# A change to a kernel

A Trainium2 kernel in raw Bass. Each change is traced through the code before it is run; then its result is given, and at the end why.

## The inputs

The reference program's inputs, by name, type and shape:

~~~text
x: float32 [128, 128, 128]
adj: float32 [128, 128, 128]
nodemask: float32 [128, 128]
L0_gnn_alpha: float32 [1]
L0_gnn_W: float32 [128, 128]
L0_gnn_b: float32 [128]
L1_gnn_weight: float32 [5, 128, 128]
L1_gnn_w_ih: float32 [384, 128]
L1_gnn_w_hh: float32 [384, 128]
L1_gnn_b_ih: float32 [384]
L1_gnn_b_hh: float32 [384]
~~~

## The kernel

This version passes the check below. Parts that the changes do not touch are left out, as marked.

~~~python
from contextlib import ExitStack
import concourse.bass as bass
from concourse import mybir
P = 128
QUADS = 4
BATCH = 4
COLS = BATCH * P
MESSAGE_SCALE = 1024.0
EPS = 1e-5
F32 = mybir.dt.float32
F32R = mybir.dt.float32r
F16 = mybir.dt.float16
ALU = mybir.AluOpType
ACT = mybir.ActivationFunctionType
AX_X = mybir.AxisListType.X
def resnorm_graph_kernel(nc, x, adj, nodemask, alpha, w0, b0, weight, w_ih, w_hh, b_ih, b_hh, out):
    GRAPHS, NODES, FEATS = x.shape
    LAYERS = weight.shape[0]
    GATES = w_ih.shape[0] // FEATS
    assert NODES == P and FEATS == P and GRAPHS == P and GATES == 3
    NQ = GRAPHS // BATCH
    GROUPS = NQ // QUADS
    STEPS = LAYERS * QUADS
    assert GROUPS * QUADS == NQ and GROUPS % 2 == 0 and LAYERS == 5
    x_v = x.rearrange("(m b) n f -> m n b f", b=BATCH)
    adj_v = adj.rearrange("(m b) i j -> m i b j", b=BATCH)
    out_v = out.rearrange("(m b) n f -> m n b f", b=BATCH)
    with ExitStack() as ctx:
        def sb(name, shape, dt=F32):
            return ctx.enter_context(nc.sbuf_tensor(name, shape, dt))
        def sem(name):
            return ctx.enter_context(nc.semaphore(name))
        ident = sb("ident", [P, P])
# ... lines 34 to 39 left out
        alpha_col = sb("alpha_col", [P, 1])
        b0_rows = sb("b0_rows", [P, P])
# ... lines 42 to 45 left out
        w_hh_hi = sb("w_hh_hi", [P, GATES * P], F32R)
        w_hh_lo = sb("w_hh_lo", [P, GATES * P], F32R)
        msg_hi = sb("msg_hi", [P, LAYERS, GATES * P], F32R)
        msg_lo = sb("msg_lo", [P, LAYERS, GATES * P], F32R)
# ... lines 50 to 77 stand in the diff
        z_gate = sb("z_gate", [P, COLS])
        cand = sb("cand", [P, COLS])
        n_gate = sb("n_gate", [P, 2, COLS])
# ... lines 81 to 90 stand in the diff
        bias_zeroed = sem("bias_zeroed")
        consts_set = sem("consts_set")
        ident_set = sem("ident_set")
        first_in = sem("first_in")
# ... lines 95 to 99 left out
        weights_turned = sem("weights_turned")
        turned_set = sem("turned_set")
        w_hh_hi_set = sem("w_hh_hi_set")
        w_hh_lo_set = sem("w_hh_lo_set")
# ... lines 104 to 111 stand in the diff
        d_inv_done = sem("d_inv_done")
        xd_done = sem("xd_done")
        adjT_mm = sem("adjT_mm")
        normT_done = sem("normT_done")
        conv_mm = sem("conv_mm")
        convT_done = sem("convT_done")
        lin_mm = sem("lin_mm")
        y0_done = sem("y0_done")
        s0_done = sem("s0_done")
        mv0_done = sem("mv0_done")
        ve0_done = sem("ve0_done")
# ... lines 123 to 131 stand in the diff
        r_mm = sem("r_mm")
        hn_mm = sem("hn_mm")
        in_mm = sem("in_mm")
        z_mm = sem("z_mm")
# ... lines 136 to 138 left out
        cand_done = sem("cand_done")
        n_done = sem("n_done")
        diff_done = sem("diff_done")
        zdiff_done = sem("zdiff_done")
# ... lines 143 to 149 stand in the diff
        ve1_done = sem("ve1_done")
        rstd1_done = sem("rstd1_done")
        shift1_done = sem("shift1_done")
        out_done = sem("out_done")
        stored = [sem(f"stored{q}") for q in range(QUADS)]
        block = ctx.enter_context(nc.Block())
        def quad_cols(b):
            return slice(b * P, (b + 1) * P)
        def by_graph(ap):
            return ap.rearrange("p (b c) -> p b c", b=BATCH)
        def wait(engine, semaphore, count):
            if not isinstance(count, int) or count > 0:
                engine.wait_ge(semaphore, count)
        def over_groups(engine, group):
            group(-1, 1, False, False, True)
            group(0, 0, False, True, True)
            with engine.Fori(0, (GROUPS - 2) // 2) as i:
                group(2 * i + 1, 1, True, True, True)
                group(2 * i + 2, 0, True, True, True)
            group(GROUPS - 1, 1, True, True, False)
# ... lines 170 to 181 stand in the diff
        def adjT_bank(here):
            return ps_a if here else ps_in
# ... lines 184 to 215 stand in the diff
        def _(pe):
            pe.wait_ge(ident_set, 2)
            pe.wait_ge(first_in, 16 * 4)
# ... lines 219 to 225 stand in the diff
                turns += [(ps_hn, GATES, weight_in[:, LAYERS - 1, :])]
                turns += [(ps_agg, l, weight_in[:, l, :]) for l in range(LAYERS - 1)]
# ... lines 228 to 233 stand in the diff
                for l, bank in enumerate(MSG_BANKS):
                    nc.tensor.matmul(bank[:, 0:GATES * P], weightT[:, l, :], w_ihT[:], start=True, stop=True)\
                        .then_inc(msg_mm, 1)
            def product(bank, weights, moving, start, stop):
# ... lines 238 to 241 left out
            def group(g, par, before, here, after):
                for s in range(STEPS):
                    n = STEPS * g + s
                    q, l = s % QUADS, s // QUADS
                    s1, s2 = s + 1, s + 2
                    state = (h_hi[:, q, :], h_lo[:, q, :])
                    msgs = (agg_hi[:, s % 2, :], agg_lo[:, s % 2, :])
                    def w_state(gate):
# ... lines 250 to 256 stand in the diff
                            pe.wait_ge(msg_lo_set, LAYERS)
                        wait(pe, h_hi_done, n + 1)
                        wait(pe, h_lo_done, n + 1)
                        wait(pe, r_done, n)
                        product(ps_r, w_state(0), state, True, False)
                        wait(pe, agg_hi_done, n + 1)
                        wait(pe, agg_lo_done, n + 1)
                        product(ps_r, w_msgs(0), msgs, False, True).then_inc(r_mm, 1)
                    if here:
# ... lines 266 to 280 stand in the diff
                    if after and k is not None:
                        m = QUADS * (g + 1) + k
                        wait(pe, xd_done, m + 1)
                        wait(pe, normT_done, m + 1)
                        wait(pe, convT_done, m)
# ... lines 286 to 293 stand in the diff
                        product(ps_in, w_msgs(2), msgs, True, True).then_inc(in_mm, 1)
                    q2, l2 = s2 % QUADS, s2 % STEPS // QUADS
                    g2 = g + s2 // STEPS
                    if l2 == 0 and (before if s2 < STEPS else here):
                        wait(pe, h_done, n + 2 - QUADS + 1)
                        wait(pe, w_done, QUADS * (g2 - 1) + q2)
                        wait(pe, convT_done, QUADS * (g2 + 1) if there(s2, before, here, after) else NQ)
# ... lines 301 to 326 stand in the diff
                        wait(pe, z_done, n)
                        product(ps_z, w_state(1), state, True, False)
                        product(ps_z, w_msgs(1), msgs, False, True).then_inc(z_mm, 1)
                    k = next_at(s, LINEAR, here)
                    if after and k is not None:
                        wait(pe, convT_done, QUADS * (g + 1) + k + 1)
                        wait(pe, y0_done, QUADS * (g + 1) + k)
                        if first_group(before, True) and k == 0:
                            pe.wait_ge(misc_set, 1)
                        for b in range(BATCH):
                            last = nc.tensor.matmul(ps_a[:, quad_cols(b)], convT[:, quad_cols(b)], w0T,
                                                    start=True, stop=True)
                        last.then_inc(lin_mm, 1)
            over_groups(pe, group)
        @block.scalar
        def _(act):
            act.dma_start(w0_in[:], w0).then_inc(first_in, 16)
            act.dma_start(mask_in[:], nodemask).then_inc(first_in, 16)
            act.wait_ge(bias_zeroed, 1)
            act.dma_start(bias_in[0:GATES, :], b_ih.rearrange("(g c) -> g c", g=GATES)).then_inc(first_in, 16)
            act.dma_start(bias_in[GATES:2 * GATES, :], b_hh.rearrange("(g c) -> g c", g=GATES)).then_inc(first_in, 16)
# ... lines 348 to 354 stand in the diff
                nc.scalar.activation(weightT[:, 0:LAYERS - 1, :].rearrange("p l d -> p (l d)"), ps_agg[:],
                                     ACT.Copy).then_inc(turned_set, 1)
# ... lines 357 to 362 stand in the diff
                                         scale=1.0 / MESSAGE_SCALE).then_inc(msg_hi_set, 1)
            def group(g, par, before, here, after):
                for s in range(STEPS):
                    n = STEPS * g + s
                    s2, s1 = s + 2, s + 1
                    q2, l2 = s2 % QUADS, s2 % STEPS // QUADS
                    par2 = (par + s2 // STEPS) % 2
                    k0 = next_at(s, NORMED, here) if after else None
                    k1 = last_at(s, LAST_NORMED, here) if before else None
                    def normed(graphs):
                        last0 = last1 = None
                        for b in graphs:
# ... lines 375 to 389 stand in the diff
                    if there(s - 1, before, here, after):
                        wait(act, z_mm, n)
                        wait(act, zdiff_done, n - 1)
                        nc.scalar.activation(z_gate[:], ps_z[:], ACT.Sigmoid, bias=bias_rz[:, 1:2]).then_inc(z_done, 1)
                    if there(s1, before, here, after):
                        if s1 % STEPS // QUADS == 0:
                            wait(act, h0_done, QUADS * (g + s1 // STEPS) + s1 % QUADS + 1)
                        else:
# ... lines 398 to 411 stand in the diff
                        wait(act, conv_mm, m + 1)
                        wait(act, lin_mm, m)
                        nc.scalar.activation(convT[:], ps_b[:], ACT.Copy).then_inc(convT_done, 1)
                    normed(range(BATCH // 2))
                    if here:
                        wait(act, cand_done, n + 1)
# ... lines 418 to 436 stand in the diff
                    if k1 is not None:
                        last1.then_inc(out_done, 1)
            over_groups(act, group)
        @block.vector
        def _(dve):
            dve.wait_ge(misc_turned, 1)
            nc.vector.tensor_copy(miscT[:].rearrange("p i c -> p (i c)"), ps_z[:, 0:3 * P]).then_inc(misc_set, 1)
            dve.wait_ge(misc_set, 1)
# ... lines 445 to 454 stand in the diff
                                                   msg_hi[:, l, :].bitcast(F32), ALU.mult, ALU.subtract)\
                        .then_inc(msg_lo_set, 1)
            def norm_stats(src, stats, mv, mv_sem):
                for b in range(BATCH):
                    nc.vector.bn_stats(stats[:, b, :], src[:, quad_cols(b)])
                dve.drain()
                for b in range(BATCH):
                    last = nc.vector.bn_aggr(mv[:, b, :], stats[:, b, :])
                last.then_inc(mv_sem, 1)
            def group(g, par, before, here, after):
                for s in range(STEPS):
                    n = STEPS * g + s
                    s2, s1 = s + 2, s + 1
# ... lines 468 to 487 stand in the diff
                        wait(dve, n_done, n)
                        nc.vector.scalar_tensor_tensor(cand[:], ps_hn[:], biasT[:, 5:6], r_gate[:], ALU.add, ALU.mult)\
                            .then_inc(rh_done, 1)
                        wait(dve, rh_done, n + 1)
                        wait(dve, in_mm, n + 1)
                        nc.vector.tensor_tensor(cand[:], ps_in[:], cand[:], ALU.add).then_inc(cand_done, 1)
                    if there(s1, before, here, after):
                        wait(dve, agg_hi_done, n + 2)
                        nc.vector.tensor_tensor(agg_lo[:, s1 % 2, :], ps_agg[:], agg_hi[:, s1 % 2, :].bitcast(F32),
                                                ALU.subtract).then_inc(agg_lo_done, 1)
                    if there(s - 1, before, here, after):
# ... lines 499 to 509 stand in the diff
                        if before and s2 >= STEPS:
                            for q in [0] if q2 == 0 else range(1, QUADS):
                                dve.wait_ge(stored[q], 16 * g)
                        for b in range(BATCH):
                            last = nc.vector.scalar_tensor_tensor(
# ... lines 515 to 568 stand in the diff
            nc.gpsimd.memset(bias_in[:], 0.0).then_inc(bias_zeroed, 1)
            nc.gpsimd.memset(ident[:], 0.0).then_inc(ident_set, 1)
            pool.wait_ge(ident_set, 1)
            nc.gpsimd.affine_select(out=ident[:], in_=ident[:], compare_op=ALU.not_equal, fill=1.0, base=0,
                                    pattern=[[-1, P]], channel_multiplier=1).then_inc(ident_set, 1)
            pool.dma_start(alpha_col[:], alpha.rearrange("(a n) -> a n", a=1).to_broadcast([P, 1]))\
                .then_inc(scalars_in, 16)
            pool.dma_start(b0_rows[:], b0.rearrange("(a n) -> a n", a=1).to_broadcast([P, P])).then_inc(scalars_in, 16)
# ... lines 577 to 588 stand in the diff
                    n = STEPS * g + s
                    s1 = s + 1
                    if there(s - 1, before, here, after):
                        wait(pool, n_done, n)
                        wait(pool, h_done, n - 1)
                        nc.gpsimd.tensor_tensor(diff[:], h[:, (s - 1) % QUADS, :], n_gate[:, (s - 1) % 2, :],
                                                ALU.subtract).then_inc(diff_done, 1)
                        wait(pool, diff_done, n)
                        wait(pool, z_done, n)
                        nc.gpsimd.tensor_tensor(diff[:], diff[:], z_gate[:], ALU.mult).then_inc(zdiff_done, 1)
                    if there(s1, before, here, after):
# ... lines 600 to 631 stand in the diff
def kernel(**inputs):
    import numpy as _np
    import concourse.bacc as _bacc
    from concourse import mybir as _mybir
# ... lines 636 to 647 left out
~~~

## The check

Each version is built for the chip and then run in the instruction-level simulator with its race detector on. The run must end, and the outputs must be finite and agree with the reference within bounds. A version can fail by a data race, a semaphore race, a deadlock, NaN or inf, wrong values, a read of memory that it has not written, or a refusal by the build. The simulator fills memory that was never written with NaN and refuses most reads of bytes that still belong to an earlier tile.

## Change 1, to the kernel above

~~~diff
--- before.py
+++ after.py
@@ -50,28 +50,28 @@
         bias_rz = sb("bias_rz", [P, 2])
         eps_tile = sb("eps_tile", [P, BATCH])
         minus_half = sb("minus_half", [P, BATCH])
-        adj_raw = sb("adj_raw", [P, 2, COLS])
-        x_raw = sb("x_raw", [P, 2, COLS])
+        adj_raw = sb("adj_raw", [P, QUADS, COLS])
+        x_raw = sb("x_raw", [P, QUADS, COLS])
         deg_sum = sb("deg_sum", [P, BATCH])
         deg = sb("deg", [P, BATCH])
-        d_inv = sb("d_inv", [P, 2, BATCH])
-        xd = sb("xd", [P, COLS])
-        normT = sb("normT", [P, COLS])
+        d_inv = sb("d_inv", [P, QUADS, BATCH])
+        xd = sb("xd", [P, 2, COLS])
+        normT = sb("normT", [P, 2, COLS])
         convT = sb("convT", [P, COLS])
         y0 = sb("y0", [P, COLS])
-        s0 = sb("s0", [P, 2, COLS])
+        s0 = sb("s0", [P, QUADS, COLS])
         adj01 = sb("adj01", [P, 2, QUADS, COLS], F16)
         x1 = sb("x1", [P, 2, QUADS, COLS])
         stats0 = sb("stats0", [P, BATCH, 6])
-        mv0 = sb("mv0", [P, 2, BATCH, 2])
-        ve0 = sb("ve0", [P, 2, BATCH])
-        rstd0 = sb("rstd0", [P, 2, BATCH])
-        shift0 = sb("shift0", [P, 2, BATCH])
+        mv0 = sb("mv0", [P, QUADS, BATCH, 2])
+        ve0 = sb("ve0", [P, QUADS, BATCH])
+        rstd0 = sb("rstd0", [P, QUADS, BATCH])
+        shift0 = sb("shift0", [P, QUADS, BATCH])
         h = sb("h", [P, QUADS, COLS])
         h_hi = sb("h_hi", [P, QUADS, COLS], F32R)
         h_lo = sb("h_lo", [P, QUADS, COLS], F32R)
-        nat_hi = sb("nat_hi", [P, 2, COLS], F16)
-        nat_lo = sb("nat_lo", [P, 2, COLS], F16)
+        turned = sb("turned", [P, 2, 2, COLS], F16)
+        nat = sb("nat", [P, 2, 2, COLS], F16)
         agg_hi = sb("agg_hi", [P, 2, COLS], F32R)
         agg_lo = sb("agg_lo", [P, 2, COLS], F32R)
         r_gate = sb("r_gate", [P, COLS])
@@ -81,10 +81,10 @@
         diff = sb("diff", [P, COLS])
         w = sb("w", [P, QUADS, COLS])
         stats1 = sb("stats1", [P, BATCH, 6])
-        mv1 = sb("mv1", [P, 2, BATCH, 2])
-        ve1 = sb("ve1", [P, 2, BATCH])
-        rstd1 = sb("rstd1", [P, 2, BATCH])
-        shift1 = sb("shift1", [P, 2, BATCH])
+        mv1 = sb("mv1", [P, QUADS, BATCH, 2])
+        ve1 = sb("ve1", [P, QUADS, BATCH])
+        rstd1 = sb("rstd1", [P, QUADS, BATCH])
+        shift1 = sb("shift1", [P, QUADS, BATCH])
         names = ("ps_t", "ps_agg", "ps_r", "ps_z", "ps_in", "ps_hn", "ps_a", "ps_b")
         ps_t, ps_agg, ps_r, ps_z, ps_in, ps_hn, ps_a, ps_b = (
             ctx.enter_context(nc.psum_tensor(name, [P, COLS], F32)) for name in names)
@@ -104,8 +104,8 @@
         msg_mm = sem("msg_mm")
         msg_hi_set = sem("msg_hi_set")
         msg_lo_set = sem("msg_lo_set")
-        adj_in = [sem(f"adj_in{i}") for i in range(2)]
-        x_in = [sem(f"x_in{i}") for i in range(2)]
+        adj_in = [sem(f"adj_in{q}") for q in range(QUADS)]
+        x_in = [sem(f"x_in{q}") for q in range(QUADS)]
         deg_sum_done = sem("deg_sum_done")
         deg_done = sem("deg_done")
         adj01_done = sem("adj01_done")
@@ -123,9 +123,9 @@
         rstd0_done = sem("rstd0_done")
         shift0_done = sem("shift0_done")
         x1_done = sem("x1_done")
-        turn_mm = sem("turn_mm")
-        nat_hi_done = sem("nat_hi_done")
-        nat_lo_done = sem("nat_lo_done")
+        turned_hi_done = sem("turned_hi_done")
+        turned_lo_done = sem("turned_lo_done")
+        nat_in = [sem(f"nat_in{i}") for i in range(2)]
         agg_mm = sem("agg_mm")
         agg_hi_done = sem("agg_hi_done")
         agg_lo_done = sem("agg_lo_done")
@@ -143,7 +143,10 @@
         h_done = sem("h_done")
         h_hi_done = sem("h_hi_done")
         h_lo_done = sem("h_lo_done")
+        first_turn_mm = sem("first_turn_mm")
         h0_done = sem("h0_done")
+        nat0_hi_done = sem("nat0_hi_done")
+        nat0_lo_done = sem("nat0_lo_done")
         last_turn_mm = sem("last_turn_mm")
         w_done = sem("w_done")
         mv1_done = sem("mv1_done")
@@ -170,12 +173,20 @@
             group(GROUPS, 0, True, False, False)
         def there(s, before, here, after):
             return before if s < 0 else here if s < STEPS else after
+        def turned_count(g, s):
+            s, g = s % STEPS, g + s // STEPS
+            return (STEPS - QUADS) * g + s - QUADS + 1
+        def nat_count(g, s):
+            s, g = s % STEPS, g + s // STEPS
+            return 16 * ((STEPS - QUADS) // 2 * g + (s - QUADS) // 2 + 1)
         def quad_at(s, phase, pace):
             k, rest = divmod(s - phase, pace)
             return k if rest == 0 and 0 <= k < QUADS else None
         DEGREE, SCALE, SPREAD, LINEAR, RESIDUAL, STATS, RSTD, NORMED = range(8)
+        FIRST_L0 = STEPS - QUADS - NORMED
+        TURN_SLOT, MESSAGE_SLOT = FIRST_L0 + 3, FIRST_L0 + 6
         def next_at(s, phase, here):
-            return quad_at(s, phase, QUADS if here else 2)
+            return quad_at(s, phase, QUADS) if here else quad_at(s, phase + FIRST_L0, 1)
         LAST_STATS, LAST_RSTD, LAST_NORMED = 2, 3, 4
         def last_at(s, phase, here):
             return quad_at(s, phase, QUADS) if here else quad_at(s, phase - LAST_STATS, 1)
@@ -184,32 +195,35 @@
         MSG_BANKS = (ps_z, ps_t, ps_r, ps_agg, ps_hn)
         def first_group(before, here):
             return not before and here
-        def setup_slot(s, before, here):
-            return not before and not here and s == 3
+        def setup_slot(s, slot, before, here):
+            return not before and not here and s == slot
         @block.sync
         def _(sp):
-            def load(m, even_odd):
-                wait(sp, adjT_mm, m - 1)
-                wait(sp, adj01_done, m - 1)
-                sp.dma_start(by_graph(adj_raw[:, even_odd, :]), adj_v[m]).then_inc(adj_in[even_odd], 16)
-                wait(sp, s0_done, m - 1)
-                sp.dma_start(by_graph(x_raw[:, even_odd, :]), x_v[m]).then_inc(x_in[even_odd], 16)
-            def store(m, q):
-                wait(sp, out_done, m + 1)
-                sp.dma_start(out_v[m], by_graph(w[:, q, :])).then_inc(stored[q], 16)
-            behind = 2 * QUADS + 1
-            for m in range(behind):
-                load(m, m % 2)
-            rounds = (NQ - behind) // QUADS
-            with sp.Fori(0, rounds) as i:
-                for k in range(QUADS):
-                    load(QUADS * i + behind + k, (behind + k) % 2)
-                    store(QUADS * i + k, k)
-            for m in range(behind + rounds * QUADS, NQ):
-                load(m, m % 2)
-                store(m - behind, (m - behind) % QUADS)
-            for m in range(NQ - behind, NQ):
-                store(m, m % QUADS)
+            def load(m, k):
+                wait(sp, adjT_mm, m - QUADS + 1)
+                wait(sp, adj01_done, m - QUADS + 1)
+                sp.dma_start(by_graph(adj_raw[:, k, :]), adj_v[m]).then_inc(adj_in[k], 16)
+                wait(sp, s0_done, m - QUADS + 1)
+                sp.dma_start(by_graph(x_raw[:, k, :]), x_v[m]).then_inc(x_in[k], 16)
+            def group(g, par, before, here, after, more):
+                for s in range(STEPS):
+                    k = last_at(s, LAST_NORMED + 1, here)
+                    if before and k is not None:
+                        m = QUADS * (g - 1) + k
+                        wait(sp, out_done, m + 1)
+                        sp.dma_start(out_v[m], by_graph(w[:, k, :])).then_inc(stored[k], 16)
+                    k = next_at(s, RESIDUAL + 1, here)
+                    if more and k is not None:
+                        load(QUADS * (g + 2) + k, k)
+            for k in range(QUADS):
+                load(k, k)
+            group(-1, 1, False, False, True, True)
+            group(0, 0, False, True, True, True)
+            with sp.Fori(0, (GROUPS - 4) // 2) as i:
+                group(2 * i + 1, 1, True, True, True, True)
+                group(2 * i + 2, 0, True, True, True, True)
+            for g in range(GROUPS - 3, GROUPS + 1):
+                group(g, g % 2, True, g < GROUPS, g < GROUPS - 1, g < GROUPS - 2)
             for q in range(QUADS):
                 sp.wait_ge(stored[q], 16 * GROUPS)
         @block.tensor
@@ -219,7 +233,7 @@
             for i, a in enumerate((w0_in, mask_in, bias_in)):
                 last = nc.tensor.transpose(ps_z[:, quad_cols(i)], a[:], ident[:])
             last.then_inc(misc_turned, 1)
-            def message_weights():
+            def turn_weights():
                 pe.wait_ge(weights_in, 16 * 3)
                 turns = [(ps_r, g, w_ih_in[:, g, :]) for g in range(GATES)]
                 turns += [(ps_hn, g, w_hh_in[:, g, :]) for g in range(GATES)]
@@ -228,6 +242,7 @@
                 for bank, i, a in turns:
                     last = nc.tensor.transpose(bank[:, quad_cols(i)], a, ident[:])
                 last.then_inc(weights_turned, 1)
+            def message_weights():
                 pe.wait_ge(misc_set, 1)
                 pe.wait_ge(turned_set, 3)
                 pe.wait_ge(w_hh_lo_set, 1)
@@ -250,7 +265,9 @@
                         return w_hh_hi[:, quad_cols(gate)], w_hh_lo[:, quad_cols(gate)]
                     def w_msgs(gate):
                         return msg_hi[:, l, quad_cols(gate)], msg_lo[:, l, quad_cols(gate)]
-                    if setup_slot(s, before, here):
+                    if setup_slot(s, TURN_SLOT, before, here):
+                        turn_weights()
+                    if setup_slot(s, MESSAGE_SLOT, before, here):
                         message_weights()
                     if here:
                         if first_group(before, here) and s == 0:
@@ -266,15 +283,18 @@
                         wait(pe, rh_done, n)
                         product(ps_hn, w_state(2), state, True, True).then_inc(hn_mm, 1)
                     if there(s1, before, here, after):
-                        wait(pe, nat_hi_done, n + 2)
-                        wait(pe, nat_lo_done, n + 2)
+                        if s1 % STEPS < QUADS:
+                            wait(pe, nat0_hi_done, QUADS * (g + s1 // STEPS) + s1 % STEPS + 1)
+                            wait(pe, nat0_lo_done, QUADS * (g + s1 // STEPS) + s1 % STEPS + 1)
+                        else:
+                            pe.wait_ge(nat_in[s1 % 2], nat_count(g, s1))
                         wait(pe, adj01_done, QUADS * (g + s1 // STEPS) + s1 % QUADS + 1)
                         wait(pe, agg_lo_done, n + 1)
                         for b in range(BATCH):
                             edges = adj01[:, (par + s1 // STEPS) % 2, s1 % QUADS, quad_cols(b)]
-                            nc.tensor.matmul(ps_agg[:, quad_cols(b)], nat_lo[:, s1 % 2, quad_cols(b)], edges,
+                            nc.tensor.matmul(ps_agg[:, quad_cols(b)], nat[:, s1 % 2, 1, quad_cols(b)], edges,
                                              start=True, stop=False)
-                            last = nc.tensor.matmul(ps_agg[:, quad_cols(b)], nat_hi[:, s1 % 2, quad_cols(b)], edges,
+                            last = nc.tensor.matmul(ps_agg[:, quad_cols(b)], nat[:, s1 % 2, 0, quad_cols(b)], edges,
                                                     start=False, stop=True)
                         last.then_inc(agg_mm, 1)
                     k = next_at(s, LINEAR, here)
@@ -286,8 +306,8 @@
                         if before:
                             wait(pe, w_done, QUADS * g)
                         for b in range(BATCH):
-                            last = nc.tensor.matmul(ps_b[:, quad_cols(b)], xd[:, quad_cols(b)],
-                                                    normT[:, quad_cols(b)], start=True, stop=True)
+                            last = nc.tensor.matmul(ps_b[:, quad_cols(b)], xd[:, k % 2, quad_cols(b)],
+                                                    normT[:, k % 2, quad_cols(b)], start=True, stop=True)
                         last.then_inc(conv_mm, 1)
                     if here:
                         wait(pe, cand_done, n)
@@ -301,26 +321,21 @@
                         for b in range(BATCH):
                             last = nc.tensor.transpose(ps_b[:, quad_cols(b)], h[:, q2, quad_cols(b)], ident[:])
                         last.then_inc(last_turn_mm, 1)
-                    if there(s2, before, here, after):
-                        if l2 == 0:
-                            wait(pe, x1_done, QUADS * g2 + q2 + 1)
-                        else:
-                            wait(pe, h_done, n + 2 - QUADS + 1)
-                        if s1 % STEPS // QUADS == 0:
-                            wait(pe, h0_done, QUADS * (g + s1 // STEPS) + s1 % QUADS + 1)
-                        else:
-                            wait(pe, nat_lo_done, n + 2)
-                        for b in range(BATCH):
-                            a = x1[:, (par + s2 // STEPS) % 2, q2, quad_cols(b)] if l2 == 0 else h[:, q2, quad_cols(b)]
-                            last = nc.tensor.transpose(ps_t[:, quad_cols(b)], a, ident[:])
-                        last.then_inc(turn_mm, 1)
+                    if l2 == 0 and there(s2, before, here, after):
+                        m = QUADS * g2 + q2
+                        wait(pe, x1_done, m + 1)
+                        wait(pe, h0_done, m)
+                        for b in range(BATCH):
+                            last = nc.tensor.transpose(ps_t[:, quad_cols(b)],
+                                                       x1[:, (par + s2 // STEPS) % 2, q2, quad_cols(b)], ident[:])
+                        last.then_inc(first_turn_mm, 1)
                     k = next_at(s, SCALE, here)
                     if after and k is not None:
                         m = QUADS * (g + 1) + k
-                        pe.wait_ge(adj_in[k % 2], 16 * (2 * (g + 1) + k // 2 + 1))
+                        pe.wait_ge(adj_in[k], 16 * (g + 2))
                         wait(pe, y0_done if here else normT_done, m)
                         for b in range(BATCH):
-                            last = nc.tensor.transpose(adjT_bank(here)[:, quad_cols(b)], adj_raw[:, k % 2, quad_cols(b)],
+                            last = nc.tensor.transpose(adjT_bank(here)[:, quad_cols(b)], adj_raw[:, k, quad_cols(b)],
                                                        ident[:])
                         last.then_inc(adjT_mm, 1)
                     if here:
@@ -348,7 +363,7 @@
             act.dma_start(w_ih_in[:], w_ih.rearrange("(g c) e -> c g e", g=GATES)).then_inc(weights_in, 16)
             act.dma_start(weight_in[:], weight.rearrange("l d e -> d l e")).then_inc(weights_in, 16)
             act.dma_start(w_hh_in[:], w_hh.rearrange("(g c) e -> c g e", g=GATES)).then_inc(weights_in, 16)
-            def message_weights():
+            def turn_weights():
                 act.wait_ge(weights_turned, 1)
                 nc.scalar.activation(w_ihT[:], ps_r[:, 0:GATES * P], ACT.Copy).then_inc(turned_set, 1)
                 nc.scalar.activation(w_hh_hi[:], ps_hn[:, 0:GATES * P], ACT.Copy).then_inc(w_hh_hi_set, 1)
@@ -357,6 +372,7 @@
                 act.wait_ge(w_hh_lo_set, 1)
                 nc.scalar.activation(weightT[:, LAYERS - 1, :], ps_hn[:, GATES * P:], ACT.Copy)\
                     .then_inc(turned_set, 1)
+            def message_weights():
                 for l, bank in enumerate(MSG_BANKS):
                     act.wait_ge(msg_mm, l + 1)
                     nc.scalar.activation(msg_hi[:, l, :], bank[:, 0:GATES * P], ACT.Copy,
@@ -375,15 +391,17 @@
                             if k0 is not None:
                                 wait(act, shift0_done, QUADS * (g + 1) + k0 + 1)
                                 last0 = nc.scalar.activation(
-                                    x1[:, 1 - par, k0, quad_cols(b)], s0[:, k0 % 2, quad_cols(b)], ACT.Identity,
-                                    bias=shift0[:, k0 % 2, b:b + 1], scale=rstd0[:, k0 % 2, b:b + 1])
+                                    x1[:, 1 - par, k0, quad_cols(b)], s0[:, k0, quad_cols(b)], ACT.Identity,
+                                    bias=shift0[:, k0, b:b + 1], scale=rstd0[:, k0, b:b + 1])
                             if k1 is not None:
                                 wait(act, shift1_done, QUADS * (g - 1) + k1 + 1)
                                 last1 = nc.scalar.activation(
                                     w[:, k1, quad_cols(b)], w[:, k1, quad_cols(b)], ACT.Identity,
-                                    bias=shift1[:, k1 % 2, b:b + 1], scale=rstd1[:, k1 % 2, b:b + 1])
+                                    bias=shift1[:, k1, b:b + 1], scale=rstd1[:, k1, b:b + 1])
                         return last0, last1
-                    if setup_slot(s, before, here):
+                    if setup_slot(s, TURN_SLOT, before, here):
+                        turn_weights()
+                    if setup_slot(s, MESSAGE_SLOT, before, here):
                         message_weights()
                     if first_group(before, here) and s == 0:
                         act.wait_ge(biases_set, 1)
@@ -398,14 +416,26 @@
                             wait(act, h_done, n + 1 - QUADS + 1)
                         nc.scalar.activation(h_hi[:, s1 % QUADS, :], h[:, s1 % QUADS, :],
                                              ACT.Copy).then_inc(h_hi_done, 1)
+                    if l2 > 0 and there(s2, before, here, after):
+                        wait(act, h_done, n + 2 - QUADS + 1)
+                        if s >= QUADS:
+                            act.wait_ge(nat_in[s % 2], nat_count(g, s))
+                        nc.scalar.activation(turned[:, s2 % 2, 0, :], h[:, q2, :], ACT.Copy,
+                                             scale=MESSAGE_SCALE).then_inc(turned_hi_done, 1)
                     if here:
                         wait(act, r_mm, n + 1)
                         wait(act, rh_done, n)
                         nc.scalar.activation(r_gate[:], ps_r[:], ACT.Sigmoid, bias=bias_rz[:, 0:1]).then_inc(r_done, 1)
                     if there(s1, before, here, after):
+                        wait(act, z_mm, n)
+                        if l2 > 0 and there(s2, before, here, after):
+                            wait(act, turned_lo_done, turned_count(g, s2))
                         wait(act, agg_mm, n + 2)
-                        wait(act, z_mm, n)
                         nc.scalar.activation(agg_hi[:, s1 % 2, :], ps_agg[:], ACT.Copy).then_inc(agg_hi_done, 1)
+                    if l2 > 0 and there(s2, before, here, after):
+                        act.dma_start_transpose(
+                            nat[:, s2 % 2, :, :].rearrange("p t (b f) -> p (t b) f", f=P),
+                            turned[:, s2 % 2, :, :].rearrange("p t c -> p (t c)")).then_inc(nat_in[s2 % 2], 16)
                     k = next_at(s, LINEAR, here)
                     if after and k is not None:
                         m = QUADS * (g + 1) + k
@@ -418,19 +448,15 @@
                         wait(act, h_done, n - 1)
                         nc.scalar.activation(n_gate[:, s % 2, :], cand[:], ACT.Tanh,
                                              bias=biasT[:, 2:3]).then_inc(n_done, 1)
-                    if there(s2, before, here, after):
+                    if l2 == 0 and there(s2, before, here, after):
+                        m = QUADS * (g + s2 // STEPS) + q2
                         wait(act, agg_mm, n + 1)
-                        if l2 == 0:
-                            wait(act, x1_done, QUADS * (g + s2 // STEPS) + q2 + 1)
-                            nc.scalar.activation(nat_hi[:, s2 % 2, :], x1[:, par2, q2, :], ACT.Copy,
-                                                 scale=MESSAGE_SCALE).then_inc(nat_hi_done, 1)
-                            wait(act, turn_mm, n + 3)
-                            wait(act, h_done, n + 2 - QUADS + 1)
-                            nc.scalar.activation(h[:, q2, :], ps_t[:], ACT.Copy).then_inc(h0_done, 1)
-                        else:
-                            wait(act, turn_mm, n + 3)
-                            nc.scalar.activation(nat_hi[:, s2 % 2, :], ps_t[:], ACT.Copy,
-                                                 scale=MESSAGE_SCALE).then_inc(nat_hi_done, 1)
+                        wait(act, x1_done, m + 1)
+                        nc.scalar.activation(nat[:, s2 % 2, 0, :], x1[:, par2, q2, :], ACT.Copy,
+                                             scale=MESSAGE_SCALE).then_inc(nat0_hi_done, 1)
+                        wait(act, first_turn_mm, m + 1)
+                        wait(act, h_done, n + 2 - QUADS + 1)
+                        nc.scalar.activation(h[:, q2, :], ps_t[:], ACT.Copy).then_inc(h0_done, 1)
                     last0, last1 = normed(range(BATCH // 2, BATCH))
                     if k0 is not None:
                         last0.then_inc(x1_done, 1)
@@ -445,10 +471,11 @@
             nc.vector.tensor_tensor(bias_rz[:], biasT[:, 0:2], biasT[:, GATES:GATES + 2], ALU.add)\
                 .then_inc(biases_set, 1)
             dve.wait_ge(scalars_in, 16 * 2)
-            def message_weights():
+            def turn_weights():
                 dve.wait_ge(w_hh_hi_set, 1)
                 nc.vector.tensor_tensor(w_hh_lo[:], ps_hn[:, 0:GATES * P], w_hh_hi[:].bitcast(F32), ALU.subtract)\
                     .then_inc(w_hh_lo_set, 1)
+            def message_weights():
                 for l, bank in enumerate(MSG_BANKS):
                     dve.wait_ge(msg_hi_set, l + 1)
                     nc.vector.scalar_tensor_tensor(msg_lo[:, l, :], bank[:, 0:GATES * P], 1.0 / MESSAGE_SCALE,
@@ -468,20 +495,27 @@
                     q2, l2 = s2 % QUADS, s2 % STEPS // QUADS
                     g2 = g + s2 // STEPS
                     par2 = (par + s2 // STEPS) % 2
-                    if setup_slot(s, before, here):
+                    if setup_slot(s, TURN_SLOT, before, here):
+                        turn_weights()
+                    if setup_slot(s, MESSAGE_SLOT, before, here):
                         message_weights()
                     k = next_at(s, NORMED, here)
                     if after and k is not None:
                         wait(dve, rstd0_done, QUADS * (g + 1) + k + 1)
-                        nc.vector.scalar_tensor_tensor(shift0[:, k % 2, :], mv0[:, k % 2, :, 0], -1.0,
-                                                       rstd0[:, k % 2, :], ALU.mult, ALU.mult)\
+                        nc.vector.scalar_tensor_tensor(shift0[:, k, :], mv0[:, k, :, 0], -1.0,
+                                                       rstd0[:, k, :], ALU.mult, ALU.mult)\
                             .then_inc(shift0_done, 1)
                     k = last_at(s, LAST_NORMED, here)
                     if before and k is not None:
                         wait(dve, rstd1_done, QUADS * (g - 1) + k + 1)
-                        nc.vector.scalar_tensor_tensor(shift1[:, k % 2, :], mv1[:, k % 2, :, 0], -1.0,
-                                                       rstd1[:, k % 2, :], ALU.mult, ALU.mult)\
+                        nc.vector.scalar_tensor_tensor(shift1[:, k, :], mv1[:, k, :, 0], -1.0,
+                                                       rstd1[:, k, :], ALU.mult, ALU.mult)\
                             .then_inc(shift1_done, 1)
+                    if l2 > 0 and there(s2, before, here, after):
+                        wait(dve, turned_hi_done, turned_count(g, s2))
+                        nc.vector.scalar_tensor_tensor(turned[:, s2 % 2, 1, :], h[:, q2, :], MESSAGE_SCALE,
+                                                       turned[:, s2 % 2, 0, :], ALU.mult, ALU.subtract)\
+                            .then_inc(turned_lo_done, 1)
                     if here:
                         wait(dve, hn_mm, n + 1)
                         wait(dve, r_done, n + 1)
@@ -499,11 +533,11 @@
                         wait(dve, zdiff_done, n)
                         nc.vector.tensor_tensor(h[:, (s - 1) % QUADS, :], n_gate[:, (s - 1) % 2, :], diff[:],
                                                 ALU.add).then_inc(h_done, 1)
-                    if there(s2, before, here, after):
-                        wait(dve, nat_hi_done, n + 3)
-                        src = x1[:, par2, q2, :] if l2 == 0 else ps_t[:]
-                        nc.vector.scalar_tensor_tensor(nat_lo[:, s2 % 2, :], src, MESSAGE_SCALE, nat_hi[:, s2 % 2, :],
-                                                       ALU.mult, ALU.subtract).then_inc(nat_lo_done, 1)
+                    if l2 == 0 and there(s2, before, here, after):
+                        wait(dve, nat0_hi_done, QUADS * g2 + q2 + 1)
+                        nc.vector.scalar_tensor_tensor(nat[:, s2 % 2, 1, :], x1[:, par2, q2, :], MESSAGE_SCALE,
+                                                       nat[:, s2 % 2, 0, :], ALU.mult, ALU.subtract)\
+                            .then_inc(nat0_lo_done, 1)
                     if l2 == 0 and (before if s2 < STEPS else here):
                         m = QUADS * (g2 - 1) + q2
                         wait(dve, last_turn_mm, m + 1)
@@ -515,54 +549,57 @@
                                 w[:, q2, quad_cols(b)], ps_b[:, quad_cols(b)], maskT[:, bass.ds(BATCH * m + b, 1)],
                                 x1[:, 1 - par2, q2, quad_cols(b)], ALU.mult, ALU.add)
                         last.then_inc(w_done, 1)
-                    k = next_at(s, RESIDUAL, here)
-                    if after and k is not None:
-                        m = QUADS * (g + 1) + k
+                    def residual(k):
+                        m = QUADS * (g + 1) + k
+                        wait(dve, s0_done, m)
                         wait(dve, lin_mm, m + 1)
                         for b in range(BATCH):
                             last = nc.vector.scalar_tensor_tensor(y0[:, quad_cols(b)], ps_a[:, quad_cols(b)],
-                                                                  d_inv[:, k % 2, b:b + 1], b0_rows[:], ALU.mult, ALU.add)
+                                                                  d_inv[:, k, b:b + 1], b0_rows[:], ALU.mult, ALU.add)
                         last.then_inc(y0_done, 1)
                         wait(dve, y0_done, m + 1)
-                        dve.wait_ge(x_in[k % 2], 16 * (2 * (g + 1) + k // 2 + 1))
-                        wait(dve, x1_done, m - 1)
-                        nc.vector.scalar_tensor_tensor(s0[:, k % 2, :], y0[:], 0.0, x_raw[:, k % 2, :], ALU.max, ALU.add)\
+                        dve.wait_ge(x_in[k], 16 * (g + 2))
+                        wait(dve, x1_done, m - QUADS + 1)
+                        nc.vector.scalar_tensor_tensor(s0[:, k, :], y0[:], 0.0, x_raw[:, k, :], ALU.max, ALU.add)\
                             .then_inc(s0_done, 1)
-                    k = next_at(s, SCALE, here)
-                    if after and k is not None:
+                    def scale(k):
                         m = QUADS * (g + 1) + k
                         wait(dve, adjT_mm, m + 1)
-                        wait(dve, conv_mm, m)
+                        wait(dve, conv_mm, m - 1)
                         nc.vector.scalar_tensor_tensor(
-                            by_graph(normT[:]), by_graph(adjT_bank(here)[:]), alpha_col[:],
+                            by_graph(normT[:, k % 2, :]), by_graph(adjT_bank(here)[:]), alpha_col[:],
                             ident[:].unsqueeze(1).to_broadcast([P, BATCH, P]), ALU.mult, ALU.add)\
                             .then_inc(normT_done, 1)
-                    k = next_at(s, STATS, here)
-                    if after and k is not None:
+                    def statistics(k):
                         wait(dve, s0_done, QUADS * (g + 1) + k + 1)
                         wait(dve, mv0_done, QUADS * (g + 1) + k)
-                        norm_stats(s0[:, k % 2, :], stats0, mv0[:, k % 2, :, :], mv0_done)
-                    k = last_at(s, LAST_STATS, here)
-                    if before and k is not None:
-                        if k > 0:
-                            dve.wait_ge(mv1_done, QUADS * (g - 1) + k)
-                        norm_stats(w[:, k, :], stats1, mv1[:, k % 2, :, :], mv1_done)
-                    k = next_at(s, DEGREE, here)
-                    if after and k is not None:
-                        m = QUADS * (g + 1) + k
-                        dve.wait_ge(adj_in[k % 2], 16 * (2 * (g + 1) + k // 2 + 1))
+                        norm_stats(s0[:, k, :], stats0, mv0[:, k, :, :], mv0_done)
+                    def degree(k):
+                        m = QUADS * (g + 1) + k
+                        dve.wait_ge(adj_in[k], 16 * (g + 2))
                         wait(dve, deg_done, m)
-                        nc.vector.reduce_sum(deg_sum[:], by_graph(adj_raw[:, k % 2, :]), axis=AX_X)\
+                        nc.vector.reduce_sum(deg_sum[:], by_graph(adj_raw[:, k, :]), axis=AX_X)\
                             .then_inc(deg_sum_done, 1)
                         wait(dve, d_inv_done, m)
                         wait(dve, deg_sum_done, m + 1)
                         nc.vector.tensor_scalar(deg[:], deg_sum[:], alpha_col[:], 1.0, ALU.mult, ALU.add)\
                             .then_inc(deg_done, 1)
-                    k = next_at(s, SPREAD, here)
-                    if after and k is not None:
+                    def pattern(k):
                         wait(dve, agg_mm, STEPS * g)
-                        nc.vector.tensor_scalar(adj01[:, 1 - par, k, :], adj_raw[:, k % 2, :], 0.0, None,
+                        nc.vector.tensor_scalar(adj01[:, 1 - par, k, :], adj_raw[:, k, :], 0.0, None,
                                                 ALU.not_equal).then_inc(adj01_done, 1)
+                    pieces = [(RESIDUAL, residual), (SCALE, scale), (STATS, statistics), (DEGREE, degree),
+                              (SPREAD, pattern)]
+                    if after:
+                        for phase, piece in pieces:
+                            k = next_at(s, phase, here)
+                            if k is not None:
+                                piece(k)
+                    k = last_at(s, LAST_STATS, here)
+                    if before and k is not None:
+                        if k > 0:
+                            dve.wait_ge(mv1_done, QUADS * (g - 1) + k)
+                        norm_stats(w[:, k, :], stats1, mv1[:, k, :, :], mv1_done)
             over_groups(dve, group)
         @block.gpsimd
         def _(pool):
@@ -577,12 +614,12 @@
             nc.gpsimd.memset(eps_tile[:], EPS).then_inc(consts_set, 1)
             nc.gpsimd.memset(minus_half[:], -0.5).then_inc(consts_set, 1)
             pool.wait_ge(consts_set, 2)
-            def norm_scale(mv, mv_sem, ve, ve_sem, rstd, rstd_sem, m, even_odd):
+            def norm_scale(mv, mv_sem, ve, ve_sem, rstd, rstd_sem, m, k):
                 wait(pool, mv_sem, m + 1)
-                nc.gpsimd.tensor_tensor(ve[:, even_odd, :], mv[:, even_odd, :, 1], eps_tile[:], ALU.add)\
+                nc.gpsimd.tensor_tensor(ve[:, k, :], mv[:, k, :, 1], eps_tile[:], ALU.add)\
                     .then_inc(ve_sem, 1)
                 wait(pool, ve_sem, m + 1)
-                nc.gpsimd.tensor_tensor(rstd[:, even_odd, :], ve[:, even_odd, :], minus_half[:], ALU.pow)\
+                nc.gpsimd.tensor_tensor(rstd[:, k, :], ve[:, k, :], minus_half[:], ALU.pow)\
                     .then_inc(rstd_sem, 1)
             def group(g, par, before, here, after):
                 for s in range(STEPS):
@@ -600,32 +637,30 @@
                         wait(pool, h_hi_done, n + 2)
                         nc.gpsimd.tensor_tensor(h_lo[:, s1 % QUADS, :], h[:, s1 % QUADS, :], h_hi[:, s1 % QUADS, :].bitcast(F32),
                                                 ALU.subtract).then_inc(h_lo_done, 1)
+                    k = next_at(s, SPREAD, here)
+                    if after and k is not None:
+                        m = QUADS * (g + 1) + k
+                        wait(pool, d_inv_done, m + 1)
+                        pool.wait_ge(x_in[k], 16 * (g + 2))
+                        wait(pool, conv_mm, m - 1)
+                        nc.gpsimd.tensor_tensor(by_graph(xd[:, k % 2, :]), by_graph(x_raw[:, k, :]),
+                                                d_inv[:, k, :].unsqueeze(2).to_broadcast([P, BATCH, P]),
+                                                ALU.mult).then_inc(xd_done, 1)
                     k = next_at(s, SCALE, here)
                     if after and k is not None:
                         m = QUADS * (g + 1) + k
                         wait(pool, deg_done, m + 1)
-                        wait(pool, y0_done, m - 1)
-                        nc.gpsimd.tensor_tensor(d_inv[:, k % 2, :], deg[:], minus_half[:], ALU.pow).then_inc(d_inv_done, 1)
-                    k = next_at(s, SPREAD, here)
-                    if after and k is not None:
-                        m = QUADS * (g + 1) + k
-                        wait(pool, d_inv_done, m + 1)
-                        pool.wait_ge(x_in[k % 2], 16 * (2 * (g + 1) + k // 2 + 1))
-                        wait(pool, conv_mm, m)
-                        nc.gpsimd.tensor_tensor(by_graph(xd[:]), by_graph(x_raw[:, k % 2, :]),
-                                                d_inv[:, k % 2, :].unsqueeze(2).to_broadcast([P, BATCH, P]),
-                                                ALU.mult).then_inc(xd_done, 1)
+                        wait(pool, y0_done, m - QUADS + 1)
+                        nc.gpsimd.tensor_tensor(d_inv[:, k, :], deg[:], minus_half[:], ALU.pow).then_inc(d_inv_done, 1)
                     k = next_at(s, RSTD, here)
                     if after and k is not None:
                         m = QUADS * (g + 1) + k
-                        wait(pool, x1_done, m - 1)
-                        norm_scale(mv0, mv0_done, ve0, ve0_done, rstd0, rstd0_done, m, k % 2)
+                        wait(pool, x1_done, m - QUADS + 1)
+                        norm_scale(mv0, mv0_done, ve0, ve0_done, rstd0, rstd0_done, m, k)
                     k = last_at(s, LAST_RSTD, here)
                     if before and k is not None:
                         m = QUADS * (g - 1) + k
-                        if k >= 2:
-                            wait(pool, out_done, m - 1)
-                        norm_scale(mv1, mv1_done, ve1, ve1_done, rstd1, rstd1_done, m, k % 2)
+                        norm_scale(mv1, mv1_done, ve1, ve1_done, rstd1, rstd1_done, m, k)
             over_groups(pool, group)
 _INS = ["x", "adj", "nodemask", "L0_gnn_alpha", "L0_gnn_W", "L0_gnn_b", "L1_gnn_weight", "L1_gnn_w_ih",
         "L1_gnn_w_hh", "L1_gnn_b_ih", "L1_gnn_b_hh"]
~~~

### Trace

1. The diff, in order.
 - Buffers: `adj_raw`, `x_raw`, `d_inv`, `s0`, `mv0`, `ve0`, `rstd0`, `shift0`, `mv1`, `ve1`, `rstd1` and `shift1` go from 2 to 4 slots. `xd` and `normT` go from 1 to 2. `nat_hi`/`nat_lo` become `nat[P,2,2,COLS]`, and `turned` of that shape is new (both F16).
 - Semaphores: `adj_in` and `x_in` have four each. `turned_hi_done`, `turned_lo_done`, `nat_in[2]`, `first_turn_mm`, `nat0_hi_done` and `nat0_lo_done` are new. `turn_mm`, `nat_hi_done` and `nat_lo_done` go.
 - Helpers: `turned_count`, `nat_count`; `next_at` in the setup group has pace 1 from slot 9; there are two setup slots, 12 and 15.
 - SP: loads and stores are issued per group.
 - : weights are turned separately, `nat` is read, and the turns into `ps_t` are only for layer 0.
 - ACT: writes `turned` high, issues a DMA transpose, and its `wait`s move.
 - DVE: writes `turned` low, pieces become functions, and `residual` gets `wait(dve, s0_done, m)`.
 - Pool: SPREAD comes before SCALE, waits take four-slot distances, and the `out_done` wait goes.

2. Space. Growth is 4+4+2+2+4+4 = 20 KiB per partition plus small tiles. The printed large tiles with the probable weight inputs come to about 150 KiB, against about 208 usable. This closes.

3. Transpose operands. `turned[:, i, :, :]` becomes `[128, 1024]` F16, and the output is `[128, 8, 128]` in SBUF. The Trainium skill's DMA page asks for HWDGE issue, a 2-byte dtype, a partition count in multiples of 16 and an SBUF destination; all hold. Block j = 4t+b gives `nat[node, t, b, feature]` from `turned[feature, t, b, node]`, the layout that the old PE turn gave. The builder's own shape checks are not visible, so a small doubt stays. All transposes come from ACT, so there is one transposing stream.

4. Is `turned` complete when the DMA is issued? ACT writes the high half. DVE has `wait(dve, turned_hi_done, turned_count(g, s2))`, writes the low half and increments `turned_lo_done`. ACT waits on that before the DMA. Counts: g=0, s2=4 gives 1; s2=19 gives 16; g=1, s2=4 gives 17. There are 16 increments per group, so these agree. The wait sits inside `if there(s1...)`; l2>0 means s2 is 4..19 and s1 is 3..18, so it always runs.

5. Can `turned[s2 % 2]` be overwritten while its transpose reads? At s=4, `nat_in[0]` must reach `nat_count(0,4)` = 16, the first transpose on it. At s=17 it is 16*(6+1) = 112 on `nat_in[1]`, step 17's. For s=2 and 3 there is no wait. Their earlier readers are steps 18 and 19 of the group before. PE waited on `nat_in` for those before `agg_mm`, and ACT waited `agg_mm` n+2 in slots 17 and 18. The chain closes it.

6. `nat` reuse. The DMA for s2 overwrites the slot of step s; ACT has passed `wait(act, agg_mm, n + 2)`, which covers steps s and s+1. Layer 0 writes after `agg_mm` n+1, which covers step s. DVE's low half follows `nat0_hi_done`. PE's `nat0` counts are 1 for step 20 of group -1, then 2, 3, 4, and 5 for the next group; the producers increment four times per group.

7. Can one `nat_in` have two DMAs in flight, so that partial increments meet a wait? The skill warns of that. The transpose of step s+2 is issued after ACT's own full-count wait for step s, or for steps 4 and 5 after PE's wait by the chain of step 5. PE's wait for s1 also precedes the `agg_mm` which gates the next issue. One is in flight per semaphore.

8. `h`. `h_done` n-1 covers step n-2, the source for s2 = s+2. DVE next writes that column at slot s+3, after it waited `turned_hi_done` at slot s. The layer-0 write of `h[:, q2]` by ACT must follow PE's last turn of the same column: the last turn is issued before the first turn, and the skill states that matmuls complete in program order, so `first_turn_mm` covers it.

9. Cycle check, slot s. ACT's high write needs DVE slot s-1. DVE's low write comes before DVE's waits on `hn_mm` and `r_done`. ACT makes `r_done` before it waits on `turned_lo_done`. PE's aggregation of s1 needs the DMA of ACT slot s-1. Before the low write DVE may wait `rstd0_done` (Pool slot s-1, after DVE statistics slot s-2) or `rstd1_done`, likewise earlier. No edge goes back.

10. Setup group. FIRST_L0 = 9: DEGREE 9..12, SCALE 10..13, SPREAD 11..14, LINEAR 12..15, RESIDUAL 13..16, STATS 14..17, RSTD 15..18, NORMED 16..19. First turns at 18 and 19 need x1 of k=0,1, made at 16 and 17. Pool's SPREAD at 11 uses `d_inv` made at 10. Each producer is in an earlier slot, or earlier in a slot. `y0` has one slot: is it overwritten while the s0 instruction reads? `wait(dve, s0_done, m)` closes that. For one-slot `convT`, ACT waits `lin_mm` m.

11. PSUM in setup. `ps_r`, `ps_hn` and `ps_agg` take turns at 12; messages at 15 wait `turned_set` 3 and `w_hh_lo_set`. `ps_in` is the adjacency bank, gated by `normT_done`; `ps_a` and `ps_b` are apart. Does the first turn at 18 hit `ps_t` while DVE reads it for `msg_lo`? It waits `x1_done` 1, which needs `shift0_done` from DVE slot 16, after slot 15's reads on a strict FIFO queue. `ps_agg` at slot 19 waits `nat0_lo_done` from DVE slot 18. Both close.

12. Two-slot `xd` and `normT` wait `conv_mm` m-1: for m=2 that is 1, so product 0 has finished reading slot 0. Four-slot inputs: `load` m=4 waits `adjT_mm`, `adj01_done` and `s0_done` ≥ 1. `d_inv` waits `y0_done` m-3. Pool's read of `x_raw` precedes `s0_done` through xd, conv, lin and y0. The `mv0`, `rstd0` and `shift0` slots are guarded by `x1_done` m-3.

13. Pool's removed `out_done` wait: who orders rewriting `rstd1[k]`? ACT's last read leads to `out_done`, then SP's store, `stored[q]`, DVE's `stored` wait at slot 18 or 19, its `w` write, `mv1_done`, and Pool. `stored` ≥ 16*g is right, because stores begin in group 1. The same chain covers `mv1` and `shift1`.

14. SP with GROUPS = 8: groups -1, 0, then 1..4 in the loop, then 5..8. Loads for g+2 run through g=5 and reach group 7; with four initial loads this is 32. Stores run in groups 1..8, also 32. `adj_in[k]` ≥ 16*(g+2) is 16 at g=-1 and 128 at g=6. A store at slot 5+4k follows ACT slot 4+4k; in group 8, store slots 3..6 follow ACT 2..5. No circular wait appears.

15. Values: the high half is F16(1024h) and the low half the rest, as the two-piece split was before. Nothing is reordered in the arithmetic.

16. Weighing. No fault was found. The riskiest new access is the transpose's read of `turned` and write of `nat`; `wait(act, turned_lo_done, ...)`, `wait(act, agg_mm, n + 2)` and `act.wait_ge(nat_in[s % 2], ...)` close it. The remaining doubt is a builder rule on the transpose form. The forecast is a pass.

Verdict before the run: it passes the check (chance of passing: 82 in 100).

### Result

The version passed the check.

## Why change 1 passed

A near version failed with a data race:

~~~text
RaceCondition: Single-core race (core 0)
WRITE(y0) without proper synchronization with prior op READ(y0) which is DVE instruction #21, but this WRITE is only synchronized with DVE instructions through #20.
Prior Instruction I-6238 : DVE TensorScalarPtr wait:S[x_in0]>=16 out=[dt.float32@s0_set:[[2048, 128], [1, 512]]] in=[dt.float32@y0_set:[[512, 128], [1, 512]], 0, dt.float32@x_raw_set:[[2048, 128], [1, 512]]] op0=AluOpType.max reverse0=False op1=AluOpType.add reverse1=False apply_transpose=False is_tensor_scalar_addr=False is_scalar_tensor_tensor=True is_tensor_tensor_scan=False negate_second_output=False  update:S[s0_done]++1
[cut]
~~~

From that version to this one:

~~~diff
--- before.py
+++ after.py
@@ -552,4 +552,5 @@
                     def residual(k):
                         m = QUADS * (g + 1) + k
+                        wait(dve, s0_done, m)
                         wait(dve, lin_mm, m + 1)
                         for b in range(BATCH):
~~~

The easiest place to break is the single-slot `y0` in the setup group. `residual(k)` writes it from `ps_a`, then reads it into `s0`. `next_at` now gives the setup group pace 1, so residuals 0 to 3 run in slots 13 to 16. In slot 14 `pieces` runs `residual(1)` before `statistics(0)`, so the `wait(dve, s0_done, ...)` in `statistics` comes too late. `lin_mm` m+1 does not cover the read of `y0` either: PE's wait on `y0_done` covers only the earlier write.

The near version differs only by lacking `wait(dve, s0_done, m)`. Its message names the pair: a WRITE of `y0` against the READ in I-6238, DVE instruction #21, synchronized only through #20. I-6238 has `wait:S[x_in0]>=16` and updates `s0_done`; it is the k=0 instruction of the setup group. With the line present, `residual(1)` waits for `s0_done` ≥ 1 first.

The old kernel ran setup at pace 2. `statistics(k)` then fell one slot after `residual(k)` and before `residual(k+1)`, so its wait gave the order. Pace 4 keeps that spacing in the main groups.

The rule comes from the message: program order on DVE alone does not order this write after that read. The Trainium skill measures stale reads after writes on one engine, not this write after a read. The effect on a chip was not run.

The trace in hindsight. The forecast was right. Step 10 decided it: it asked whether `y0` can be overwritten during the `s0` read and closed that with `wait(dve, s0_done, m)`, the line whose absence gives the near version's race. It did not work out that `statistics(0)` follows `residual(1)` in slot 14, which is why the line is needed. Step 3 left the builder's checks on the transpose shapes open, and the result settles that the build accepts them. Step 2 guessed at weight inputs in left-out lines; the result settles that the space is enough. What the chip does was not run.

To carry over. When a software pipeline's pace is shortened, recheck each single-slot buffer against the piece that carried the wait on its last read: if the next writer is a compute instruction that now runs before that piece, and no other wait or drain covers the read, it needs its own wait, even on the same engine; where the read and the write are both compute on one engine, an explicit drain between them serves too.
